# A change to a kernel

A Trainium2 kernel in raw Bass. Each change is traced through the code before it is run; then its result is given, and at the end why.

## The inputs

The reference program's inputs, by name, type and shape:

~~~text
x: float32 [64, 64, 256]
ctx_1024: float32 [64, 256, 256]
mask_Bx1x1xS2_bk0: bool [64, 1, 1, 256]
L0_xattn_Wq: float32 [256, 256]
L0_xattn_Wk: float32 [256, 256]
L0_xattn_Wv: float32 [256, 256]
L0_xattn_Wo: float32 [256, 256]
L0_xattn_rel_bias: float32 [16, 32]
L0_attn_norm_g: float32 [256]
L0_attn_norm_b: float32 [256]
L0_attn_Wq: float32 [256, 1024]
L0_attn_Wkv: float32 [256, 2048]
L0_attn_q_scale: float32 [64]
L0_attn_k_scale: float32 [64]
L0_attn_null_kv: float32 [16, 4, 64]
L0_attn_Wout: float32 [1024, 256]
L0_ffn_wi: float32 [1024, 256]
L0_ffn_bi: float32 [1024]
L0_ffn_wo: float32 [256, 1024]
L0_ffn_bo: float32 [256]
L0_ffn_lora_A: float32 [8, 16, 256]
L0_ffn_lora_B: float32 [8, 1024, 16]
L0_ffn_gate_w: float32 [8, 256]
L0_ffn_gate_b: float32 [8]
~~~

## The kernel

This version passes the check below. Parts that the changes do not touch are left out, as marked.

~~~python
from contextlib import ExitStack
import numpy as np
import concourse.bass as bass
from concourse import mybir
F32, F16 = mybir.dt.float32, mybir.dt.float16
I32, U8 = mybir.dt.int32, mybir.dt.uint8
ALU = mybir.AluOpType
ACT = mybir.ActivationFunctionType
AX = mybir.AxisListType.X
P = 128
B, TQ, TK, D = 64, 64, 256, 256
BU = P // TQ
UNITS = B // BU
KD = D // P
XH, XD = 16, D // 16
XPAIRS = XH // 2
XTILES = BU * XPAIRS
NBUCKET, DIAGS = 32, TQ + TK
AH, AD, NNULL = 16, 64, 2
INNER = AH * AD
AK = TQ + NNULL
APAIRS = AH // 2
FF, E, R = 1024, 8, 16
FC = FF // P
# ... lines 25 to 30 stand in the diff
PV_LAG = 2
S_BUFS, PT_BUFS = TURN_LAG + 1, PV_LAG + 1
SLOTS = range(-14, 2 * (XTILES + TURN_LAG + PV_LAG))
SLOT = dict(
# ... lines 35 to 38 left out
    pe_f_second=(15, 24), pe_f_y=(41,),
    act_x_copy_k=(-14, -14), act_x_copy_turned=(-13,), act_x_spread_q=(-10,), act_x_copy_v=(-3, 6),
    act_f_copy_turned=(-9,), act_a_copy_turned=(-13, -10), act_a_copy_k=(-7, -7), act_a_copy_q=(-1, -1),
# ... lines 42 to 48 stand in the diff
    dve_a_softmax_end=(21, 21), dve_a_split_pv=(38, 41), dve_f_logits=(2,), dve_f_route=(3,),
# ... lines 50 to 62 stand in the diff
    a_kept=1, a_stats=4, a_rstd=4, a_normed=2, a_turned=2, a_turned_copied=1, ax_split=2, an_split=2, aq_done=2, ak_done=2,
    av_done=2, aq_copied=2, ak_copied=2, av_copied=4, a_squared=4, a_sumsq=2, a_len=4, a_unit=2,
    aq_turned=2, aq_spread=2, ak_turned=2, ak_placed=2, as_done=4, as_biased=4, a_soft=10,
# ... lines 66 to 70 left out
ONCE = ("consts", "rel_loaded", "first_consts", "table_stored", "table_loaded", "set_pe", "set_act", "set_dve", "set_pool",
        "half", "staged0", "staged1", "split_hi", "split_lo")
def constants():
    r = np.arange(DIAGS) - (TQ - 1)
# ... lines 75 to 79 left out
    q = np.arange(TQ)[:, None]
    col = np.concatenate([NNULL + np.arange(TQ), np.arange(NNULL)])[None, :]
    dist = -np.abs(col - (q + NNULL)).astype(np.float32)
    alibi = slopes[None, :, None] * dist[:, None, :]
    alibi = np.where((col > q + NNULL)[:, None, :], np.float32(-MASKED), alibi)
    alibi = np.tile(alibi, (BU, 1, 1)).astype(np.float32)
# ... lines 86 to 95 left out
def build(nc, io, out):
    with ExitStack() as ctx:
        def sb(name, shape, dt=F32):
            return ctx.enter_context(nc.sbuf_tensor(name, shape, dt))
        def bank(name):
            return ctx.enter_context(nc.psum_tensor(name, [P, 512], F32))
        sem = {n: ctx.enter_context(nc.semaphore(n)) for n in (*PER_UNIT, *ONCE)}
        def at(name, u, k):
            return u * PER_UNIT[name] + k
        def seen(u):
            return not isinstance(u, int) or u >= 0
        def lone(eng, name, u, k):
            value = at(name, u, k)
            if not isinstance(value, int):
                value = eng.to_reg(value)
                eng.wait_ge(sem["consts"], 16)
            return value
        def split(name, shape):
            return sb(name, [shape[0], 2, *shape[1:]], F16)
# ... lines 115 to 119 left out
        f_bi, f_bis = sb("f_bi", [BIAS_ROWS, 2 * P]), sb("f_bis", [BIAS_ROWS, 2 * P], F16)
        f_chunk = sb("f_chunk", [BIAS_ROWS, 4, P], F16)
# ... lines 122 to 127 left out
        reltab = sb("reltab", [XH, DIAGS])
        bias = sb("bias", [P, XPAIRS, TK])
        nulls = sb("nulls", [AH * NNULL, AD])
# ... lines 131 to 142 stand in the diff
        o_half, o_sum = sb("o_half", [P, KD, BU, TQ]), sb("o_sum", [P, KD, BU, TQ])
        oT = split("oT", [P, KD, BU, TQ])
        x1 = sb("x1", [P, D])
# ... lines 146 to 156 left out
        akT = sb("akT", [P, APAIRS, BU, AK])
        av = sb("av", [AK, BU, INNER])
# ... lines 159 to 172 left out
        ps_s = [bank("ps_s0"), bank("ps_s1")]
# ... lines 174 to 182 left out
        def due(name, s):
            return [n for n, slot in enumerate(SLOT[name]) if slot == s]
        def last_user(t, bufs):
            return XTILES - 1 - (XTILES - 1 - t) % bufs
        def steps(eng, step):
            for i in range(3):
                step(i, True, i >= 1, i >= 2)
            with eng.Fori(3, UNITS - 1) as i:
                step(i, True, True, True)
            for i in range(UNITS - 1, UNITS + 2):
                step(i, i < UNITS, i - 1 < UNITS, True)
# ... lines 194 to 205 left out
        def _(sp):
            def load(u):
                if seen(u - 1):
                    sp.wait_ge(sem["x_normed"], lone(sp, "x_normed", u - 1, 1))
                if seen(u - 1):
                    sp.wait_ge(sem["x_kept"], lone(sp, "x_kept", u - 1, 1))
# ... lines 212 to 224 stand in the diff
            const.n = 0
            def piece(n):
                if n >= 2:
                    sp.wait_ge(sem["split_lo"], n - 1)
                name, first, cols, _ = pieces[n]
                src = io[name][:, first:first + cols].rearrange("(c p) n -> p c n", p=P)
                to = staged(n)[0].rearrange("p (c n) -> p c n", n=cols)
                sp.dma_start(to, src).then_inc(sem["staged1" if n % 2 else "staged0"], 16)
# ... lines 233 to 238 stand in the diff
            sp.dma_start(parity_down[:], io["c_parity_down"]).then_inc(sem["first_consts"], 16)
            sp.dma_start(parity[:], io["c_parity"]).then_inc(sem["first_consts"], 16)
            sp.wait_ge(sem["set_dve"], 1)
            sp.dma_start(table_ap, reltab[:].unsqueeze(1).broadcast_to([XH, TQ, DIAGS]))\
# ... lines 243 to 245 left out
            sp.wait_ge(sem["table_stored"], 16)
            for h2 in range(2):
                src = bass.AP(table_ap.tensor, h2 * TQ * DIAGS + TQ - 1,
                              [[DIAGS - 1, TQ], [2 * TQ * DIAGS, XPAIRS], [1, TK]])
                sp.dma_start(bias[h2 * TQ:(h2 + 1) * TQ, :, :], src).then_inc(sem["table_loaded"], 16)
            const(nulls[:], io["null_k"])
            const(av[TQ:AK, 0, :], io["null_v"])
            const(av[TQ:AK, 1, :], io["null_v"])
            sp.wait_ge(sem["half"], 2)
            const(f_bi[0:4, :], io["f_bi"])
            const(f_bi[32:BIAS_ROWS, :], io["f_bi"])
            const(f_chunk[:], io["c_chunk"])
            const(f_bo2[:], io["f_bo"].partition_broadcast(P))
            const(f_gb[:], io["f_gb"].partition_broadcast(P))
            const(lower[:], io["c_lower"])
            const(a_g[:], io["a_g"])
            const(a_b[:], io["a_b"])
            for h2 in range(2):
                const(a_qs[h2 * AD:(h2 + 1) * AD, :], io["a_qs"])
                const(a_ks[h2 * AD:(h2 + 1) * AD, :], io["a_ks"])
# ... lines 266 to 273 stand in the diff
                if do_f:
                    u = i - 2
                    sp.wait_ge(sem["out_ready"], lone(sp, "out_ready", u, 1))
                    sp.dma_start(out[bass.ts(u, P), :], f_out[:]).then_inc(sem["out_stored"], 16)
            steps(sp, step)
            sp.wait_ge(sem["out_stored"], 16 * UNITS)
        ALL_CONST = 16 * N_CONST
        @block.tensor
        def _(pe):
            mm, turn = nc.tensor.matmul, nc.tensor.transpose
            def mm3(to, left, right, start, stop, **flags):
                mm(to, left(0), right(0), start=start, stop=False, **flags)
                mm(to, left(0), right(1), start=False, stop=False, **flags)
                return mm(to, left(1), right(0), start=False, stop=stop, **flags)
            def setup_table():
                pe.wait_ge(sem["rel_loaded"], 32)
                mm(ps_s[0][0:XH, 0:DIAGS], relT[:], onehot[:], start=True, stop=True)\
# ... lines 291 to 298 left out
            def x_k(u, g):
                if isinstance(u, int) and u == 0:
# ... lines 301 to 303 left out
                if seen(u - 1):
                    pe.wait_ge(sem["biased"], at("biased", u - 1, XTILES - 1 + g))
# ... lines 306 to 308 left out
                last.then_inc(sem["k_done"], 1)
            def x_v(u, n):
                if isinstance(u, int) and u == 0:
                    pe.wait_ge(sem["split_lo"], 2)
                if seen(u - 1):
                    pe.wait_ge(sem["probs_copied"], at("probs_copied", u - 1, XTILES - 1 + n))
                for j in range(2):
                    t = 2 * n + j
                    for c in range(KD):
                        last = mm3(ps_t[n][:, j * D:(j + 1) * D],
                                   lambda k: ctxS[:, k, c, t * P:(t + 1) * P],
                                   lambda k: wv[:, k, c, :], c == 0, c == KD - 1)
                last.then_inc(sem["v_done"], 1)
# ... lines 322 to 328 left out
            def x_q(u):
                if isinstance(u, int) and u == 0:
                    pe.wait_ge(sem["split_lo"], 3)
                pe.wait_ge(sem["x_turned_copied"], at("x_turned_copied", u, 2))
                for g in range(KD):
                    for c in range(KD):
                        last = mm3(ps_o[:, 256 + g * P:256 + (g + 1) * P],
                                   lambda k: wq[:, k, c, g * P:(g + 1) * P], lambda k: xnT[:, k, c, :],
                                   c == 0, c == KD - 1)
# ... lines 338 to 352 stand in the diff
                    pe.wait_ge(sem["v_copied"], at("v_copied", u, t + 1))
                else:
                    pe.wait_ge(sem["probs_copied"], at("probs_copied", u, t - 1))
                for c in range(2):
                    last = turn(ps_t[t % 2][:, c * P:(c + 1) * P], S[:, t % S_BUFS, c * P:(c + 1) * P], ident[:])
                last.then_inc(sem["probs_turned"], 1)
            def x_pv(u, t):
                b, pair = t // XPAIRS, t % XPAIRS
                g, p4 = pair // 4, pair % 4
                pe.wait_ge(sem["probs_copied"], at("probs_copied", u, t + 1))
                if t == 0:
                    pe.wait_ge(sem["v_copied"], at("v_copied", u, 2))
                o = ps_o[32 * p4:32 * p4 + 32, (g * BU + b) * P:(g * BU + b + 1) * P]
                for c in range(2):
                    last = mm(o, v[:, 2 * b + c, pair * 32:(pair + 1) * 32], pT[:, t % PT_BUFS, c, :],
                              start=(c == 0), stop=(c == 1))
                last.then_inc(sem["pv_done"], 1)
            def x_out(u):
                pe.wait_ge(sem["merged"], at("merged", u, 2))
                for g in range(KD):
                    last = mm3(ps_o[:, 0:D], lambda k: oT[:, k, g].rearrange("p b q -> p (b q)"),
# ... lines 374 to 412 left out
            def a_turn_kq(u, which, n):
# ... lines 414 to 419 left out
                for j in range(4):
                    pair = 4 * n + j
# ... lines 422 to 473 left out
            def f_turn_z(u):
                pe.wait_ge(sem["z_routed"], at("z_routed", u, 3))
                pe.wait_ge(sem["z_copied"], at("z_copied", u, 1))
                for n, m in enumerate((0, 2)):
                    last = turn(ps_f[:, n * P:(n + 1) * P], zr[:, m].rearrange("p e r -> p (e r)"), ident[:])
                last.then_inc(sem["z_turned"], 1)
            def f_first(u, n):
# ... lines 481 to 484 left out
                mm(ps_f[:], f_bis[:, n * P:(n + 1) * P], f_chunk[:].rearrange("k j t -> k (j t)"),
                   start=True, stop=False, skip_group_check=True)
                for j in range(4):
                    f = (4 * n + j) * P
                    for c in range(KD):
                        mm3(ps_f[:, j * P:(j + 1) * P], lambda k: f_wi[:, k, c, f:f + P],
                            lambda k: fT[:, k, c, :], False, False, skip_group_check=True)
                    last = mm3(ps_f[:, j * P:(j + 1) * P], lambda k: f_loraB[:, k, f:f + P],
                               lambda k: zT[:, k, 0, :], False, False, skip_group_check=True)
                last.then_inc(sem["hid_first"], 1)
            def f_second(u, n):
                pe.wait_ge(sem["relu_done"], at("relu_done", u, n + 1))
                for j in range(4):
                    f = (4 * n + j) * P
                    last = mm3(ps_f[:, j * P:(j + 1) * P], lambda k: f_loraB[:, k, f:f + P],
                               lambda k: zT[:, k, 1, :], False, j == 3, skip_group_check=True)
                last.then_inc(sem["hid_second"], 1)
            def f_y(u):
                pe.wait_ge(sem["hid_split"], at("hid_split", u, 2))
                for c in range(FC):
                    last = mm3(ps_f[:, 0:D], lambda k: hT[:, k, c, :], lambda k: f_wo[:, k, c, :],
                               c == 0, c == FC - 1)
# ... lines 507 to 512 stand in the diff
                    setup_nulls()
                    pe.wait_ge(sem["split_lo"], len(pieces))
                    pe.wait_ge(sem["set_dve"], 7)
                for s in SLOTS:
                    if do_x:
# ... lines 518 to 522 left out
                    if do_x:
# ... lines 524 to 530 left out
                    if do_x:
# ... lines 532 to 566 left out
                    if do_x:
# ... lines 568 to 570 left out
                        if s % 2 == 1 and 0 <= t - TURN_LAG < XTILES:
# ... lines 572 to 576 left out
        def _(act):
            go = nc.scalar.activation
            def setup_nulls():
                act.wait_ge(sem["consts"], ALL_CONST)
                act.wait_ge(sem["set_pe"], 2)
                src = ps_a[0][0:AD, 0:AH * NNULL].rearrange("d (pair h n) -> d h pair n", h=2, n=NNULL)
                for h2 in range(2):
                    for b in range(BU):
                        last = go(akT[h2 * AD:(h2 + 1) * AD, :, b, TQ:AK], src[:, h2], ACT.Copy)
                last.then_inc(sem["set_act"], 1)
            def split_hi(n):
                act.wait_ge(sem["staged1" if n % 2 else "staged0"], 16 * (n // 2 + 1))
                src, hi, _ = staged(n)
                go(hi, src, ACT.Copy, scale=UP).then_inc(sem["split_hi"], 1)
            def x_split_ctx(u):
                act.wait_ge(sem["ctx_loaded"], at("ctx_loaded", u, 16))
                if seen(u - 1):
                    act.wait_ge(sem["v_done"], at("v_done", u - 1, 2))
                go(ctxS[:, 0].rearrange("p c n -> p (c n)"), ctxT[:].rearrange("p c b k -> p (c b k)"),
                   ACT.Copy).then_inc(sem["ctx_split"], 1)
            def x_copy_turned(u):
                act.wait_ge(sem["x_turned"], at("x_turned", u, 1))
                go(xnT[:, 0].rearrange("p c t -> p (c t)"), ps_o[:, 0:2 * P], ACT.Copy)\
                    .then_inc(sem["x_turned_copied"], 1)
# ... lines 601 to 614 stand in the diff
                              scale=parity_down[:, h2:h2 + 1])
                last.then_inc(sem["q_hi"], 1)
            def x_exp(u, t):
                act.wait_ge(sem["biased"], at("biased", u, t + 1))
                go(S[:, t % S_BUFS, :], S[:, t % S_BUFS, :], ACT.Exp, bias=x_nmx[:, t:t + 1], scale=-1.0,
# ... lines 620 to 628 left out
            def x_copy_v(u, n):
                if n == 0:
                    if seen(u - 1):
                        act.wait_ge(sem["pv_done"], at("pv_done", u - 1, XTILES))
                act.wait_ge(sem["v_done"], at("v_done", u, n + 1))
                go(v[:, 2 * n:2 * n + 2, :].rearrange("p t d -> p (t d)"), ps_t[n][:], ACT.Copy,
                   scale=DOWN).then_inc(sem["v_copied"], 1)
            def x_merge(u):
                act.wait_ge(sem["pv_done"], at("pv_done", u, XTILES))
                if seen(u - 1):
                    act.wait_ge(sem["merge_b"], at("merge_b", u - 1, 2))
                o = ps_o[:].rearrange("p (g b h q) -> p g b h q", g=KD, b=BU, h=2)
                go(o_half[:].rearrange("p g b q -> p (g b) q"),
                   o.rearrange("p g b h q -> p (g b) h q")[:, :, 0, :],
                   ACT.Copy, scale=parity[:, 0:1]).then_inc(sem["merge_a"], 1)
# ... lines 644 to 648 left out
            def a_copy_turned(u, n):
# ... lines 650 to 655 left out
                else:
                    if seen(u - 1):
                        act.wait_ge(sem["aq_done"], at("aq_done", u - 1, 2))
                    for c in range(KD):
                        last = go(a_nT[:, c, :], ps_a[0][:, (2 + c) * P:(3 + c) * P], ACT.Identity,
                                  bias=a_b[:, c:c + 1], scale=a_g[:, c:c + 1])
# ... lines 662 to 665 left out
            def a_copy_raw(u, which, n):
# ... lines 667 to 671 left out
                go(a_raw[:, which, 8 * n:8 * n + 8, :].rearrange("p h d -> p (h d)"),
                   ps_a[1 - n][:], ACT.Copy, scale=DOWN).then_inc(sem[copied], 1)
                if seen(u - 1) and n == 0:
                    act.wait_ge(sem["a_sumsq"], at("a_sumsq", u - 1, which + 1))
                go(a_sq[:, which, 8 * n:8 * n + 8, :].rearrange("p h d -> p (h d)"),
                   ps_a[1 - n][:], ACT.Square, scale=DOWN).then_inc(sem["a_squared"], 1)
            def a_copy_v(u, n):
# ... lines 679 to 682 left out
                for b in range(BU):
                    go(av[0:TQ, b, n * 512:(n + 1) * 512], ps_a[1 - n][b * TQ:(b + 1) * TQ, :],
                       ACT.Copy, scale=DOWN).then_inc(sem["av_copied"], 1)
            def a_exp(u, half):
                act.wait_ge(sem["a_soft"], at("a_soft", u, 2 * half + 2))
# ... lines 688 to 731 left out
            def a_spread(u, n):
# ... lines 733 to 736 left out
                for h2 in range(2):
                    rows = slice(h2 * AD, (h2 + 1) * AD)
# ... lines 739 to 741 left out
            def step(i, do_x, do_a, do_f):
                ua, uf = i - 1, i - 2
                ahead = do_x and not (isinstance(i, int) and i + 1 >= UNITS)
# ... lines 745 to 807 left out
        def _(dve):
            tt, ts, stt = nc.vector.tensor_tensor, nc.vector.tensor_scalar, nc.vector.scalar_tensor_tensor
            def setup_table():
                dve.wait_ge(sem["set_pe"], 1)
                nc.vector.tensor_copy(reltab[:], ps_s[0][0:XH, 0:DIAGS]).then_inc(sem["set_dve"], 1)
            def setup():
                dve.wait_ge(sem["consts"], ALL_CONST)
                tt(a_qk[:], a_qs[:], a_ks[:], ALU.mult).then_inc(sem["set_dve"], 1)
                dve.wait_ge(sem["set_dve"], 2)
                ts(a_qk[:], a_qk[:], 8.0, None, ALU.mult).then_inc(sem["set_dve"], 1)
# ... lines 818 to 820 left out
                ts(f_bo2[:], f_bo2[:], 2.0, None, ALU.mult).then_inc(sem["set_dve"], 1)
                ts(f_bis[:], f_bi[:], UP, None, ALU.mult).then_inc(sem["set_dve"], 1)
# ... lines 823 to 825 left out
            def split_lo(n):
                dve.wait_ge(sem["split_hi"], n + 1)
                src, hi, lo = staged(n)
                stt(lo, src, UP, hi, ALU.mult, ALU.subtract).then_inc(sem["split_lo"], 1)
            def stats(u, src, st, mv, name, k):
                nc.vector.bn_stats(st, src).then_inc(sem[name], 1)
                dve.wait_ge(sem[name], lone(dve, name, u, 2 * k + 1))
                nc.vector.bn_aggr(mv, st).then_inc(sem[name], 1)
            def norm(src, dst, mv, rs):
                return ts(dst, src, mv[:, 0:1], rs[:, 1:2], ALU.subtract, ALU.mult)
# ... lines 836 to 843 left out
            def rest(to, of, less):
                return tt(to, of, less, ALU.subtract)
# ... lines 846 to 849 left out
            def x_spread_q(u):
                dve.wait_ge(sem["q_hi"], at("q_hi", u, 1))
                q = ps_o[:, 256:512].rearrange("p (n q) -> p n q", q=TQ)
                for h2 in range(2):
                    hi, lo = (qT[:, k, :, :, h2].rearrange("p g b q -> p (g b) q") for k in range(2))
                    last = stt(lo, q, parity_down[:, h2:h2 + 1], hi, ALU.mult, ALU.subtract)
                last.then_inc(sem["q_spread"], 1)
            def x_split_k(u, g):
                dve.wait_ge(sem["k_hi"], at("k_hi", u, g + 1))
                hi, lo = (kT[:, k, g].rearrange("p b k -> p (b k)") for k in range(2))
                stt(lo, ps_s[g][:], DOWN, hi, ALU.mult, ALU.subtract).then_inc(sem["k_copied"], 1)
# ... lines 861 to 874 stand in the diff
                dve.wait_ge(sem["exp_done"], at("exp_done", u, t + 1))
                nc.vector.reciprocal(x_inv[:, t:t + 1], x_sum[:, t:t + 1]).then_inc(sem["recip_done"], 1)
                dve.wait_ge(sem["recip_done"], at("recip_done", u, t + 1))
                ts(S[:, t % S_BUFS, :], S[:, t % S_BUFS, :], x_inv[:, t:t + 1], None, ALU.mult)\
                    .then_inc(sem["probs_ready"], 1)
            def x_merge(u):
                dve.wait_ge(sem["merge_a"], at("merge_a", u, 1))
                o = ps_o[:].rearrange("p (g b h q) -> p g b h q", g=KD, b=BU, h=2)
                for g in range(KD):
                    stt(o_sum[:, g], o[:, g, :, 1, :], parity[:, 1:2], o_half[:, g], ALU.mult, ALU.add)\
# ... lines 885 to 887 left out
            def x_residual(u):
# ... lines 889 to 894 left out
                stt(x1[:], ps_o[:, 0:D], DOWN, x_res[:], ALU.mult, ALU.add).then_inc(sem["x1_ready"], 1)
# ... lines 896 to 925 left out
            def a_place_keys(u, n):
# ... lines 927 to 930 left out
                nc.vector.tensor_copy(
                    akT[:, 4 * n:4 * n + 4, :, 0:TQ],
                    ps_a[1 - n][:].rearrange("p (j b t) -> p j b t", j=4, b=BU)).then_inc(sem["ak_placed"], 1)
            def a_bias(u, n):
# ... lines 935 to 938 left out
                tt(aS[:, 4 * n:4 * n + 4, :], ps_a[(n + 1) % 2][:, 0:4 * AK].rearrange("p (h k) -> p h k", h=4),
                   alibi[:, 4 * n:4 * n + 4, :], ALU.add).then_inc(sem["as_biased"], 1)
            def a_softmax_top(u, part):
                h = slice(8 * part, 8 * part + 8)
                dve.wait_ge(sem["as_biased"], at("as_biased", u, 2 * part + 2))
                nc.vector.tensor_reduce(a_mx[:, h], aS[:, h, :], AX, ALU.max).then_inc(sem["a_soft"], 1)
                dve.wait_ge(sem["a_soft"], at("a_soft", u, 2 * part + 1))
                tt(aS[:, h, :], aS[:, h, :], a_mx[:, h].unsqueeze(2).broadcast_to([P, 8, AK]), ALU.subtract)\
                    .then_inc(sem["a_soft"], 1)
            def a_softmax_end(u, part):
                h = slice(8 * part, 8 * part + 8)
                dve.wait_ge(sem["a_exp"], at("a_exp", u, part + 1))
                nc.vector.tensor_reduce(a_sum[:, h], aS[:, h, :], AX, ALU.add).then_inc(sem["a_soft"], 1)
                dve.wait_ge(sem["a_soft"], at("a_soft", u, 4 + 3 * part + 1))
                nc.vector.reciprocal(a_sum[:, h], a_sum[:, h]).then_inc(sem["a_soft"], 1)
                dve.wait_ge(sem["a_soft"], at("a_soft", u, 4 + 3 * part + 2))
# ... lines 955 to 960 left out
            def a_residual(u):
# ... lines 962 to 967 left out
                stt(x2[:], ps_a[1][:, 0:D], DOWN, a_res[:], ALU.mult, ALU.add).then_inc(sem["x2_ready"], 1)
# ... lines 969 to 984 left out
            def f_logits(u):
# ... lines 986 to 988 left out
                ts(z[:, 0:P], ps_f[:, 0:P], DOWN, None, ALU.mult).then_inc(sem["z_copied"], 1)
                stt(g_s[:], ps_f[:, P:P + E], DOWN, f_gb[:], ALU.mult, ALU.add).then_inc(sem["route"], 1)
# ... lines 991 to 993 left out
            def f_route(u):
# ... lines 995 to 997 left out
                ts(g_s[:], g_e[:], g_1[:, 2:3], None, ALU.mult).then_inc(sem["route"], 1)
# ... lines 999 to 1002 left out
                tt(g_eq[:], other, mine, ALU.is_equal).then_inc(sem["route"], 1)
                dve.wait_ge(sem["route"], at("route", u, 5))
                tt(g_eq[:], g_eq[:], lower[:], ALU.mult).then_inc(sem["route"], 1)
                dve.wait_ge(sem["route"], at("route", u, 6))
                tt(g_gt[:], g_gt[:], g_eq[:], ALU.add).then_inc(sem["route"], 1)
                dve.wait_ge(sem["route"], at("route", u, 7))
                nc.vector.tensor_reduce(g_rank[:], g_gt[:], AX, ALU.add).then_inc(sem["route"], 1)
# ... lines 1010 to 1020 left out
                for n in range(2):
                    tt(zr[:, n], zs, g_sel[:, n, :].unsqueeze(2).broadcast_to([P, E, R]), ALU.mult)\
                        .then_inc(sem["z_routed"], 1)
                dve.wait_ge(sem["z_routed"], at("z_routed", u, 2))
                tt(zr[:, 2], zr[:, 1], zr[:, 0], ALU.subtract).then_inc(sem["z_routed"], 1)
            def f_second(u, n):
                dve.wait_ge(sem["hid_second"], at("hid_second", u, n + 1))
                h = f_h[:, 4 * n:4 * n + 4, :].rearrange("p c t -> p (c t)")
                stt(h, ps_f[:], 0.0, h, ALU.max, ALU.add).then_inc(sem["hid_ready"], 1)
            def f_split_hid(u, n):
                dve.wait_ge(sem["hid_hi"], at("hid_hi", u, n + 1))
                c = slice(4 * n, 4 * n + 4)
                stt(hT[:, 1, c, :], f_h[:, c, :], DOWN, hT[:, 0, c, :], ALU.mult, ALU.subtract)\
                    .then_inc(sem["hid_split"], 1)
            def f_final(u):
# ... lines 1036 to 1038 left out
                stt(f_out[:], ps_f[:, 0:D], DOWN, f_bo2[:], ALU.mult, ALU.add).then_inc(sem["y_sum"], 1)
                dve.wait_ge(sem["y_sum"], at("y_sum", u, 1))
                dve.wait_ge(sem["f_kept"], at("f_kept", u, 1))
                stt(f_out[:], f_out[:], g_1[:, 3:4], f_res[:], ALU.mult, ALU.add)\
                    .then_inc(sem["out_ready"], 1)
            setup_table()
            x_stats(0)
            split_lo(0)
            x_norm(0)
# ... lines 1048 to 1053 stand in the diff
                for s in SLOTS:
                    if do_a:
                        for n in due("dve_x_residual", s):
                            x_residual(ua)
                    if do_x:
                        for n in due("dve_x_split_turned", s):
                            x_split_turned(i)
                        for n in due("dve_x_split_k", s):
# ... lines 1062 to 1064 left out
                    if do_f:
                        for n in due("dve_a_residual", s):
# ... lines 1067 to 1113 left out
                    if ahead:
# ... lines 1115 to 1118 left out
                    if do_x:
                        t = s // 2
                        if s % 2 == 0 and 0 <= t < XTILES:
                            x_bias(i, t)
                        if s % 2 == 1 and 0 <= t - 1 < XTILES:
                            x_scale(i, t - 1)
                if isinstance(i, int) and i == 0:
                    setup()
                if do_x:
                    x_merge(i)
            steps(dve, step)
        @block.gpsimd
        def _(pool):
            tt, ts = nc.gpsimd.tensor_tensor, nc.gpsimd.tensor_scalar
            def setup():
# ... lines 1134 to 1148 stand in the diff
                ts(rs[:, 0:1], mv[:, 1:2], EPS, None, ALU.add).then_inc(sem[done], 1)
                pool.wait_ge(sem[done], lone(pool, done, u, 2 * k + 1))
                tt(rs[:, 1:2], rs[:, 0:1], half[:, 0:1], ALU.pow).then_inc(sem[done], 1)
            def x_rstd(u):
                if seen(u - 1):
                    pool.wait_ge(sem["x_normed"], lone(pool, "x_normed", u - 1, 1))
                rstd(u, x_mv, x_rs, "x_stats", "x_rstd", 0)
            def x_split_ctx(u):
                pool.wait_ge(sem["ctx_split"], lone(pool, "ctx_split", u, 1))
                tt(ctxS[:, 1].rearrange("p c n -> p (c n)"), ctxT[:].rearrange("p c b k -> p (c b k)"),
                   ctxS[:, 0].rearrange("p c n -> p (c n)"), ALU.subtract).then_inc(sem["ctx_split"], 1)
            def x_keep(u):
                pool.wait_ge(sem["x_loaded"], lone(pool, "x_loaded", u, 16))
                if seen(u - 1):
                    pool.wait_ge(sem["x1_ready"], lone(pool, "x1_ready", u - 1, 1))
                pool.tensor_copy(x_res[:], x_ld[:]).then_inc(sem["x_kept"], 1)
# ... lines 1165 to 1181 stand in the diff
                rstd(u, a_mv[:, k], a_rs[:, k], "a_stats", "a_rstd", k)
            def a_keep(u):
                pool.wait_ge(sem["x1_ready"], lone(pool, "x1_ready", u, 1))
                if seen(u - 1):
                    pool.wait_ge(sem["x2_ready"], lone(pool, "x2_ready", u - 1, 1))
                pool.tensor_copy(a_res[:], x1[:]).then_inc(sem["a_kept"], 1)
            def a_length(u, which):
                pool.wait_ge(sem["a_sumsq"], lone(pool, "a_sumsq", u, which + 1))
                if seen(u - 1):
                    pool.wait_ge(sem["a_unit"], lone(pool, "a_unit", u - 1, which + 1))
                ln = a_len[:, which, :]
                ts(ln, ln, 1e-24, None, ALU.max).then_inc(sem["a_len"], 1)
                pool.wait_ge(sem["a_len"], lone(pool, "a_len", u, 2 * which + 1))
                tt(ln, ln, half[:, 0:AH], ALU.pow).then_inc(sem["a_len"], 1)
            def f_keep(u):
                pool.wait_ge(sem["x2_ready"], lone(pool, "x2_ready", u, 1))
                if seen(u - 1):
                    pool.wait_ge(sem["out_ready"], lone(pool, "out_ready", u - 1, 1))
                pool.tensor_copy(f_res[:], x2[:]).then_inc(sem["f_kept"], 1)
            def f_rstd(u):
                if seen(u - 1):
                    pool.wait_ge(sem["f_normed"], lone(pool, "f_normed", u - 1, 1))
                rstd(u, f_mv, f_rs, "f_stats", "f_rstd", 0)
            setup()
            x_rstd(0)
# ... lines 1207 to 1215 stand in the diff
                for s in SLOTS:
                    if do_f:
                        for n in due("pool_f_rstd", s):
# ... lines 1219 to 1224 left out
                    if do_x:
                        for n in due("pool_x_keep", s):
                            if not (isinstance(i, int) and i == 0):
                                x_keep(i)
                    if do_a:
                        for n in due("pool_a_keep", s):
                            a_keep(ua)
# ... lines 1232 to 1240 stand in the diff
                        for n in due("pool_x_mask", s):
# ... lines 1242 to 1249 stand in the diff
def kernel(**inputs):
    import concourse.bacc as bacc
    from concourse.bass_utils import run_bass_kernel_spmd
# ... lines 1253 to 1256 left out
    arrays = dict(
        x=a["x"].reshape(B * TQ, D),
        ctxT=a["ctx_1024"].reshape(UNITS, BU, TK, KD, P).transpose(0, 4, 3, 1, 2).reshape(UNITS * P, KD * BU * TK),
        mask=a["mask_Bx1x1xS2_bk0"].reshape(UNITS, BU * TK).view(np.int32),
# ... lines 1261 to 1275 left out
    io = {k: nc.dram_tensor("in_" + k, val.shape, mybir.dt.from_np(val.dtype), kind="ExternalInput").ap()
          for k, val in arrays.items()}
    out = nc.dram_tensor("out", [B * TQ, D], F32, kind="ExternalOutput").ap()
# ... lines 1279 to 1281 left out
~~~

## The check

Each version is built for the chip and then run in the instruction-level simulator with its race detector on. The run must end, and the outputs must be finite and agree with the reference within bounds. A version can fail by a data race, a semaphore race, a deadlock, NaN or inf, wrong values, a read of memory that it has not written, or a refusal by the build. The simulator fills memory that was never written with NaN and refuses most reads of bytes that still belong to an earlier tile.

## Change 1, to the kernel above

~~~diff
--- before.py
+++ after.py
@@ -25,6 +25,8 @@
 BIAS_ROWS = 36
 EPS = 1e-5
 MASKED = float(2.0 ** 100)
+KEEP = 65504.0
+MASK_ROW = 96
 BIG = 3.0e38
 UP, DOWN = 2.0 ** 8, 2.0 ** -8
 TURN_LAG = 3
@@ -42,7 +44,7 @@
     act_a_copy_v=(5, 7), act_a_spread=(12, 12), act_a_exp=(17, 21), act_a_copy_probs=(22, 22, 22, 22),
     act_a_copy_pv=(38, 38), act_f_exp=(-3,), act_f_copy_z=(4,), act_f_relu=(8, 19), act_f_split_hid=(21, 28),
     act_x_split_ctx=(17,),
-    dve_x_residual=(-12,), dve_x_split_turned=(-9,), dve_a_residual=(-9,), dve_x_split_k=(-13, -3),
+    dve_x_residual=(-12,), dve_x_split_turned=(-9,), dve_a_residual=(-9,), dve_x_split_k=(-13, -12),
     dve_x_spread_q=(-5,), dve_f_stats=(-7,), dve_a_stats=(-11, -10), dve_f_norm=(-6,), dve_a_norm=(-11, -8),
     dve_f_split_turned=(-3,), dve_a_split_turned=(-8, 0), dve_a_lengths=(2, 4), dve_a_unit=(8, 10),
     dve_a_place_keys=(10, 12), dve_a_bias=(17, 17, 18, 20), dve_a_softmax_top=(17, 21),
@@ -50,13 +52,13 @@
     dve_f_split_z=(6,), dve_f_second=(15, 21), dve_f_split_hid=(27, 36), dve_f_final=(41,), dve_x_stats=(-7,),
     dve_x_norm=(33,),
     pool_f_rstd=(6,), pool_a_rstd=(-1, 0), pool_a_length=(22, 29), pool_x_keep=(-5,), pool_a_keep=(16,),
-    pool_f_keep=(1,), pool_x_bias_second=(6, 6), pool_x_bias_first=(31, 39), pool_x_rstd=(35,),
-    pool_x_mask=(16,), pool_x_split_ctx=(40,),
+    pool_f_keep=(1,), pool_x_rstd=(35,), pool_x_mask=(16,), pool_x_split_ctx=(40,),
 )
 PER_UNIT = dict(
     x_loaded=16, ctx_loaded=16, mask_loaded=16, out_stored=16,
     x_stats=2, x_rstd=2, x_normed=1, x_kept=1, x_turned=1, x_turned_copied=2, ctx_split=2, q_done=1,
-    q_hi=1, q_spread=1, k_done=2, k_hi=2, k_copied=2, v_done=2, v_copied=2, mask_scaled=1, bias_masked=4,
+    q_hi=1, q_spread=1, k_done=2, k_hi=2, k_copied=2, v_done=2, v_copied=2, mask_scaled=1, mask_stacked=16,
+    k_stacked=16 * 12, q_stacked=16 * 12,
     scores_done=XTILES, biased=XTILES, exp_done=XTILES, recip_done=XTILES, probs_ready=XTILES,
     probs_turned=XTILES, probs_copied=XTILES, pv_done=XTILES, merge_a=1, merge_b=2, merged=2, xo_done=1,
     x1_ready=1,
@@ -131,12 +133,13 @@
         null_sq = sb("null_sq", [AH * NNULL, AD])
         null_len, half = sb("null_len", [AH * NNULL, 2]), sb("half", [P, 2 * AH])
         x_ld, x_res, x_n = sb("x_ld", [P, D]), sb("x_res", [P, D]), sb("x_n", [P, D])
-        ctxT, mask32, negm = sb("ctxT", [P, KD, BU, TK]), sb("mask32", [P, BU * TK // 4], I32), sb("negm", [P, BU, TK])
+        ctxT, mask32, negm = sb("ctxT", [P, KD, BU, TK]), sb("mask32", [32, BU * TK // 4], I32), sb("negm", [32, BU * TK], F16)
         x_st, x_mv, x_rs = sb("x_st", [P, 6]), sb("x_mv", [P, 2]), sb("x_rs", [P, 2])
         ctxS, xnT = split("ctxS", [P, KD, BU * TK]), split("xnT", [P, KD, P])
         qT = split("qT", [P, KD, BU, 2, TQ])
         kT, v = split("kT", [P, KD, BU, TK]), sb("v", [P, BU * 2, D])
-        bm = sb("bm", [P, BU, XPAIRS, TK])
+        qst = sb("qst", [P, XPAIRS, BU, 2 * TQ], F16)
+        kst = sb("kst", [P, XPAIRS, BU, TK], F16)
         S = sb("S", [P, S_BUFS, TK])
         x_nmx, x_sum, x_inv = sb("x_nmx", [P, XTILES]), sb("x_sum", [P, XTILES]), sb("x_inv", [P, XTILES])
         pT = sb("pT", [P, PT_BUFS, 2, P])
@@ -212,13 +215,34 @@
                 sp.dma_start(x_ld[:], io["x"][bass.ts(u, P), :]).then_inc(sem["x_loaded"], 16)
                 if seen(u - 1):
                     sp.wait_ge(sem["mask_scaled"], lone(sp, "mask_scaled", u - 1, 1))
-                sp.dma_start(mask32[:], io["mask"][bass.ts(u, 1), :].broadcast_to([P, BU * TK // 4])).then_inc(sem["mask_loaded"], 16)
+                sp.dma_start(mask32[:], io["mask"][bass.ts(u, 1), :].broadcast_to([32, BU * TK // 4])).then_inc(sem["mask_loaded"], 16)
+            def load_ctx(u):
                 if seen(u - 1):
                     sp.wait_ge(sem["ctx_split"], lone(sp, "ctx_split", u - 1, 2))
                 if seen(u - 1):
                     sp.wait_ge(sem["v_done"], lone(sp, "v_done", u - 1, 2))
                 sp.dma_start(ctxT[:].rearrange("p c b k -> p (c b k)"),
                              io["ctxT"][bass.ts(u, P), :]).then_inc(sem["ctx_loaded"], 16)
+            def stack_mask(u):
+                sp.wait_ge(sem["mask_scaled"], lone(sp, "mask_scaled", u, 1))
+                if seen(u - 1):
+                    sp.wait_ge(sem["scores_done"], lone(sp, "scores_done", u - 1, XTILES))
+                sp.dma_start(kst[MASK_ROW:P].rearrange("p n b k -> p n (b k)"),
+                             negm[:].unsqueeze(1).broadcast_to([32, XPAIRS, BU * TK])).then_inc(sem["mask_stacked"], 16)
+            def stack_k(u):
+                sp.wait_ge(sem["k_copied"], lone(sp, "k_copied", u, 2))
+                for j, part in enumerate((0, 1, 0)):
+                    for p4 in range(4):
+                        sp.dma_start(kst[32 * j:32 * j + 32, p4:XPAIRS:4].rearrange("p g b k -> p g (b k)"),
+                                     kT[32 * p4:32 * p4 + 32, part].rearrange("p g b k -> p g (b k)"))\
+                            .then_inc(sem["k_stacked"], 16)
+            def stack_q(u):
+                sp.wait_ge(sem["q_spread"], lone(sp, "q_spread", u, 1))
+                for j, part in enumerate((0, 0, 1)):
+                    for p4 in range(4):
+                        sp.dma_start(qst[32 * j:32 * j + 32, p4:XPAIRS:4].rearrange("p g b m -> p g (b m)"),
+                                     qT[32 * p4:32 * p4 + 32, part].rearrange("p g b h q -> p g (b h q)"))\
+                            .then_inc(sem["q_stacked"], 16)
             def const(dst, src):
                 sp.dma_start(dst, src).then_inc(sem["consts"], 16)
                 const.n += 1
@@ -233,6 +257,7 @@
             sp.dma_start(relT[:], io["relT"]).then_inc(sem["rel_loaded"], 16)
             sp.dma_start(onehot[:], io["c_onehot"]).then_inc(sem["rel_loaded"], 16)
             load(0)
+            load_ctx(0)
             piece(0)
             piece(1)
             sp.dma_start(ident[:], io["c_ident"]).then_inc(sem["first_consts"], 16)
@@ -266,8 +291,16 @@
             const(alibi[:], io["c_alibi"])
             assert const.n == N_CONST
             def step(i, do_x, do_a, do_f):
-                if do_x and not (isinstance(i, int) and i + 1 >= UNITS):
+                if do_x:
+                    stack_mask(i)
+                    stack_k(i)
+                ahead = do_x and not (isinstance(i, int) and i + 1 >= UNITS)
+                if ahead:
                     load(i + 1)
+                if do_x:
+                    stack_q(i)
+                if ahead:
+                    load_ctx(i + 1)
                 if isinstance(i, int) and i == 0:
                     for n in range(X_PIECES, len(pieces)):
                         piece(n)
@@ -338,15 +371,15 @@
                 last.then_inc(sem["q_done"], 1)
             def x_scores(u, t):
                 b, pair = t // XPAIRS, t % XPAIRS
-                g, p4 = pair // 4, pair % 4
                 if t == 0:
-                    pe.wait_ge(sem["q_spread"], at("q_spread", u, 1))
+                    pe.wait_ge(sem["mask_stacked"], at("mask_stacked", u, 16))
+                    pe.wait_ge(sem["k_stacked"], at("k_stacked", u, 16 * 12))
+                    pe.wait_ge(sem["q_stacked"], at("q_stacked", u, 16 * 12))
                     pe.wait_ge(sem["k_copied"], at("k_copied", u, 2))
                 elif t >= 2:
                     pe.wait_ge(sem["biased"], at("biased", u, t - 1))
-                rows = slice(32 * p4, 32 * p4 + 32)
-                mm3(ps_s[t % 2][:, 0:TK], lambda k: qT[rows, k, g, b].rearrange("p h q -> p (h q)"),
-                    lambda k: kT[rows, k, g, b, :], True, True).then_inc(sem["scores_done"], 1)
+                mm(ps_s[t % 2][:, 0:TK], qst[:, pair, b, :], kst[:, pair, b, :], start=True, stop=True)\
+                    .then_inc(sem["scores_done"], 1)
             def x_turn_probs(u, t):
                 pe.wait_ge(sem["probs_ready"], at("probs_ready", u, t + 1))
                 if t < 2:
@@ -507,6 +540,7 @@
                 last.then_inc(sem["y_done"], 1)
             setup_table()
             pe.wait_ge(sem["first_consts"], 48)
+            pe.wait_ge(sem["half"], 3)
             def step(i, do_x, do_a, do_f):
                 ua, uf = i - 1, i - 2
                 if isinstance(i, int) and i == 1:
@@ -601,14 +635,14 @@
             def x_copy_k(u, g):
                 if g == 0:
                     if seen(u - 1):
-                        act.wait_ge(sem["scores_done"], at("scores_done", u - 1, XTILES))
+                        act.wait_ge(sem["k_stacked"], at("k_stacked", u - 1, 16 * 12))
                 act.wait_ge(sem["k_done"], at("k_done", u, g + 1))
                 go(kT[:, 0, g].rearrange("p b k -> p (b k)"), ps_s[g][:], ACT.Copy, scale=DOWN)\
                     .then_inc(sem["k_hi"], 1)
             def x_spread_q(u):
                 act.wait_ge(sem["q_done"], at("q_done", u, 1))
                 if seen(u - 1):
-                    act.wait_ge(sem["scores_done"], at("scores_done", u - 1, XTILES))
+                    act.wait_ge(sem["q_stacked"], at("q_stacked", u - 1, 16 * 12))
                 q = ps_o[:, 256:512].rearrange("p (n q) -> p n q", q=TQ)
                 for h2 in range(2):
                     last = go(qT[:, 0, :, :, h2].rearrange("p g b q -> p (g b) q"), q, ACT.Copy,
@@ -861,14 +895,12 @@
             def x_bias(u, t):
                 b, pair = t // XPAIRS, t % XPAIRS
                 dve.wait_ge(sem["scores_done"], lone(dve, "scores_done", u, t + 1))
-                if pair % (XPAIRS // 2) == 0:
-                    dve.wait_ge(sem["bias_masked"], lone(dve, "bias_masked", u, t // (XPAIRS // 2) + 1))
                 if t >= S_BUFS:
                     dve.wait_ge(sem["probs_turned"], lone(dve, "probs_turned", u, t - S_BUFS + 1))
                 elif seen(u - 1):
                     dve.wait_ge(sem["probs_turned"], lone(dve, "probs_turned", u - 1, last_user(t, S_BUFS) + 1))
                 nc.vector.tensor_tensor_reduce(
-                    out=S[:, t % S_BUFS, :], in0=ps_s[t % 2][:, 0:TK], in1=bm[:, b, pair, :], scale=-1.0,
+                    out=S[:, t % S_BUFS, :], in0=ps_s[t % 2][:, 0:TK], in1=bias[:, pair, :], scale=-1.0,
                     scalar=BIG, op0=ALU.add, op1=ALU.min, accum_out=x_nmx[:, t:t + 1])\
                     .then_inc(sem["biased"], 1)
             def x_scale(u, t):
@@ -1048,6 +1080,7 @@
             for n in range(1, X_PIECES):
                 split_lo(n)
             dve.wait_ge(sem["first_consts"], 48)
+            dve.wait_ge(sem["table_loaded"], 32)
             def step(i, do_x, do_a, do_f):
                 ua, uf = i - 1, i - 2
                 ahead = do_x and not (isinstance(i, int) and i + 1 >= UNITS)
@@ -1134,15 +1167,17 @@
                 pool.memset(half[:], -0.5).then_inc(sem["half"], 1)
                 pool.memset(f_bi[:], 0.0).then_inc(sem["half"], 1)
                 pool.wait_ge(sem["half"], 2)
+                pool.memset(qst[MASK_ROW:P], KEEP).then_inc(sem["half"], 1)
+                pool.wait_ge(sem["half"], 3)
             def setup_nulls():
                 pool.wait_ge(sem["consts"], ALL_CONST)
                 tt(null_sq[:], nulls[:], nulls[:], ALU.mult).then_inc(sem["set_pool"], 1)
                 pool.memset(qz[:], 0.0).then_inc(sem["set_pool"], 1)
                 pool.wait_ge(sem["set_dve"], 4)
                 ts(null_len[:, 1:2], null_len[:, 0:1], 1e-24, None, ALU.max).then_inc(sem["half"], 1)
-                pool.wait_ge(sem["half"], 3)
+                pool.wait_ge(sem["half"], 4)
                 tt(null_len[:, 1:2], null_len[:, 1:2], half[0:32, 0:1], ALU.pow).then_inc(sem["half"], 1)
-                pool.wait_ge(sem["half"], 4)
+                pool.wait_ge(sem["half"], 5)
                 ts(nulls[:], nulls[:], null_len[:, 1:2], None, ALU.mult).then_inc(sem["set_pool"], 1)
             def rstd(u, mv, rs, stats, done, k):
                 pool.wait_ge(sem[stats], lone(pool, stats, u, 2 * k + 2))
@@ -1165,17 +1200,8 @@
             def x_mask(u):
                 pool.wait_ge(sem["mask_loaded"], lone(pool, "mask_loaded", u, 16))
                 if seen(u - 1):
-                    pool.wait_ge(sem["bias_masked"], lone(pool, "bias_masked", u - 1, 4))
-                ts(negm[:].rearrange("p b k -> p (b k)"), mask32[:].bitcast(U8), MASKED, -MASKED, ALU.mult, ALU.add).then_inc(sem["mask_scaled"], 1)
-            def x_bias(u, n):
-                half_pairs = XPAIRS // 2
-                b, pairs = n // 2, slice(n % 2 * half_pairs, (n % 2 + 1) * half_pairs)
-                if n == 0:
-                    pool.wait_ge(sem["mask_scaled"], lone(pool, "mask_scaled", u, 1))
-                if seen(u - 1):
-                    pool.wait_ge(sem["biased"], lone(pool, "biased", u - 1, half_pairs * (n + 1)))
-                tt(bm[:, b, pairs], bias[:, pairs], negm[:, b, :].unsqueeze(1).broadcast_to([P, half_pairs, TK]),
-                   ALU.add).then_inc(sem["bias_masked"], 1)
+                    pool.wait_ge(sem["mask_stacked"], lone(pool, "mask_stacked", u - 1, 16))
+                ts(negm[:], mask32[:].bitcast(U8), KEEP, -KEEP, ALU.mult, ALU.add).then_inc(sem["mask_scaled"], 1)
             def a_rstd(u, k):
                 if seen(u - 1):
                     pool.wait_ge(sem["a_normed"], lone(pool, "a_normed", u - 1, k + 1))
@@ -1207,9 +1233,6 @@
             x_split_ctx(0)
             x_keep(0)
             x_mask(0)
-            pool.wait_ge(sem["table_loaded"], 32)
-            x_bias(0, 0)
-            x_bias(0, 1)
             def step(i, do_x, do_a, do_f):
                 ua, uf = i - 1, i - 2
                 ahead = do_x and not (isinstance(i, int) and i + 1 >= UNITS)
@@ -1232,9 +1255,6 @@
                     if do_f:
                         for n in due("pool_f_keep", s):
                             f_keep(uf)
-                    if do_x:
-                        for n in due("pool_x_bias_second", s):
-                            x_bias(i, 2 + n)
                     if ahead:
                         for n in due("pool_x_rstd", s):
                             x_rstd(i + 1)
@@ -1242,8 +1262,6 @@
                             x_mask(i + 1)
                         for n in due("pool_x_split_ctx", s):
                             x_split_ctx(i + 1)
-                        for n in due("pool_x_bias_first", s):
-                            x_bias(i + 1, n)
                 if isinstance(i, int) and i == 0:
                     setup_nulls()
             steps(pool, step)
~~~

### Trace

1. The diff, in order.
 - Constants: KEEP = 65504 and MASK_ROW = 96 are added.
 - SLOT: the second `dve_x_split_k` moves from -3 to -12, and the pool bias slots go.
 - PER_UNIT: `bias_masked` goes; `mask_stacked=16`, `k_stacked=192` and `q_stacked=192` come.
 - Buffers: mask32 and negm shrink to 32 partitions, negm becomes F16, bm goes, qst and kst come.
 - SP: load is cut into load and load_ctx, with stack_mask, stack_k and stack_q added and the step reordered.
 - PE: x_scores becomes one K=128 matmul with new waits, plus a wait on half 3.
 - ACT: two WAR waits change.
 - DVE: x_bias reads bias, with a new `table_loaded` wait.
 - Pool: a qst memset, half counts moved by one, x_mask rewritten, x_bias removed.

2. Space. bm took 2*8*256*4 = 16384 bytes per partition. qst takes 8*2*128*2 = 4096 and kst 8*2*256*2 = 8192. The total falls.

3. Which bytes feed the new matmul? kst rows 0..95 come from `for j, part in enumerate((0, 1, 0))`, and `p4:XPAIRS:4` gives pairs p4 and p4+4, that is g = 0 and 1. Source rows `32 * p4` match the old `rows`. For pair 5: p4 = 1, g = 1, from kT[32:64, part, 1]. q uses parts (0, 0, 1), so the three blocks are q0k0, q0k1 and q1k0, exactly the old mm3 terms. Shapes are [32, 2, 512] to [32, 2, 512] for k and [32, 2, 256] to [32, 2, 256] for q. The (h q) flattening gives the 128 columns. All are F16, so no DMA casts, and the partitions stay in dim 0, as the Trainium skill's DMA page requires.

4. Rows 96..127. qst is set by `pool.memset(qst[MASK_ROW:P], KEEP)`; kst by stack_mask, [32, 8, 512] from negm with a zero-step source dim. A DMA source may repeat. Every row 0..127 of both tensors has a writer before the first read, provided the waits hold.

5. Are the mask numbers sound? Mask 1 gives 65504 - 65504 = 0; mask 0 gives -65504, finite in F16. The 32 rows sum to -32*65504² ≈ -1.37e11, finite in fp32. Exp of that minus the row maximum is 0. In a wholly masked row the fp32 step near 2^37 is thousands, so scores of ordinary size vanish and the row is uniform, as with 2^100. The old negm path in `bm` is replaced once, not doubled, since in1 is plain `bias[:, pair, :]`.

6. Matmul operands: stationary [128, 128], moving [128, 256], both F16, output 256 fp32 columns in one bank. Legal, and start and stop close a single group.

7. half: memset 1, memset 2, wait 2, qst memset 3, wait 3. setup_nulls: ts makes 4, `wait_ge 4`, pow makes 5, `wait_ge 5`. PE waits 3, and SP's wait for 2 still covers the f_bi memset. The counts agree.

8. RAW on kst and qst. k_stacked gets 12 DMAs * 16 = 192, and the waits ask for the full total: 192 for u = 0, 384 for u = 1, 6144 for u = 31. Could later increments fill an earlier wait? stack_k(u+1) waits for k_copied(u+1), which needs ACT's x_copy_k(u+1, 0), and that first waits for k_stacked of u. q is the same through x_spread_q. For mask_stacked, SP waits for all `scores_done` of u first. Shared semaphores therefore never mix units.

9. WAR. stack_mask(u) waits for `scores_done` u-1 at XTILES, and stack_k and stack_q follow on the same SP stream, so kst and qst are free. kT hi is guarded by the k_stacked wait on ACT; the DVE lo write follows k_hi. qT is alike through q_hi. negm: x_mask waits for mask_stacked u-1. mask32: load waits for mask_scaled u-1.

10. PE lost its direct `q_spread` wait. Does ps_o[:, 256:512] lose its guard before x_pv? q_stacked needs the DMAs issued after SP's wait on q_spread, which follows q_hi, so both readers are finished. The `k_copied` wait remains for the ps_s banks. Closed.

11. Bias. SP writes bias by two DMAs, total 32, and DVE now waits for `table_loaded` 32 before step 0. Before that SP waits for set_dve 1 and table_stored; DVE has run setup_table by then, and split_lo for the first pieces comes before the wait. Lines 243 to 245 are left out; what SP does there cannot be read. No printed cycle.

12. Deadlock in steady state. SP: stack_mask(i), stack_k(i), load(i+1), stack_q(i), load_ctx(i+1). DVE's x_stats(i+1) stands at slot -7 and needs load(i+1). Does load(i+1) wait on DVE past -7? stack_k needs k_copied 2, now issued at slots -13 and -12; at the old -3 this would have been a cycle. load needs x_normed(i), issued at slot 33 of the previous step, and x_kept(i), whose pool op needs x1_ready(i-1) from DVE slot -12. It closes. stack_q needs q_spread at slot -5, after x_stats, and SP reaches it after load. It closes.

13. DVE at -12 needs k_hi 2; ACT's two copies both sit at -14, so ACT asks for k_done 2 before anything later. PE's x_k slots are left out; x_k itself waits on biased of the previous unit, issued in the previous step. PE reaches scores t = 0 only after stack_q. load_ctx waits for v_done(i, 2); SP has nothing left then that PE's x_v needs.

14. Ends. i = 0: the seen() guards drop all u-1 waits; mask_scaled(0) comes from the pool prologue, and the remaining pieces now also follow stack_q(0). i = 31: the stacks run, load and load_ctx do not. i = 32, 33: no stacks, and nobody waits for any. Middle trips use register values, on SP and Pool through lone.

15. Removed pool waits: x_bias waited on biased and mask_scaled only for bm. x_split_ctx, x_keep and x_rstd each carry their own waits. No printed access leaned on them.

16. No fault is found. The riskiest new access is the DMA read of kT and qT beside the next unit's overwrite, closed by the ACT waits on k_stacked and q_stacked; the riskiest ordering is load(i+1) against x_stats, closed by the move to -12. The left-out PE slots keep a small chance of a hang. The forecast is a pass.

Verdict before the run: it passes the check (chance of passing: 84 in 100).

### Result

The version passed the check.

## Why change 1 passed

A near version failed with a data race:

~~~text
RaceCondition: Serialization hazard (Pool instruction with Q7 core 6 writing SBUF partitions 96-111 then Pool instruction with Q7 core 0 writing SBUF partitions 96-111): the earlier instruction is Pool instruction #5 and engine Pool is only synchronized with Pool instructions through #4 when the current instruction issues; two Q7 cores both reading, or both writing, the same 16 SBUF partitions at the same time can corrupt data and hang the Pool engine (seen on trn2 hardware). Make the Pool engine wait for the earlier instruction's completion before it issues the current one.
Earlier instruction:
[cut]
~~~

From that version to this one:

~~~diff
--- before.py
+++ after.py
@@ -217,4 +217,5 @@
                     sp.wait_ge(sem["mask_scaled"], lone(sp, "mask_scaled", u - 1, 1))
                 sp.dma_start(mask32[:], io["mask"][bass.ts(u, 1), :].broadcast_to([32, BU * TK // 4])).then_inc(sem["mask_loaded"], 16)
+            def load_ctx(u):
                 if seen(u - 1):
                     sp.wait_ge(sem["ctx_split"], lone(sp, "ctx_split", u - 1, 2))
@@ -257,4 +258,5 @@
             sp.dma_start(onehot[:], io["c_onehot"]).then_inc(sem["rel_loaded"], 16)
             load(0)
+            load_ctx(0)
             piece(0)
             piece(1)
@@ -293,7 +295,11 @@
                     stack_mask(i)
                     stack_k(i)
+                ahead = do_x and not (isinstance(i, int) and i + 1 >= UNITS)
+                if ahead:
+                    load(i + 1)
+                if do_x:
                     stack_q(i)
-                if do_x and not (isinstance(i, int) and i + 1 >= UNITS):
-                    load(i + 1)
+                if ahead:
+                    load_ctx(i + 1)
                 if isinstance(i, int) and i == 0:
                     for n in range(X_PIECES, len(pieces)):
@@ -535,4 +541,5 @@
             setup_table()
             pe.wait_ge(sem["first_consts"], 48)
+            pe.wait_ge(sem["half"], 3)
             def step(i, do_x, do_a, do_f):
                 ua, uf = i - 1, i - 2
@@ -1160,4 +1167,5 @@
                 pool.memset(half[:], -0.5).then_inc(sem["half"], 1)
                 pool.memset(f_bi[:], 0.0).then_inc(sem["half"], 1)
+                pool.wait_ge(sem["half"], 2)
                 pool.memset(qst[MASK_ROW:P], KEEP).then_inc(sem["half"], 1)
                 pool.wait_ge(sem["half"], 3)
~~~

The change adds a third Pool memset, `pool.memset(qst[MASK_ROW:P], KEEP)`. The first, `pool.memset(half[:], -0.5)`, starts at partition 0 and covers 128 partitions, so core 6 writes partitions 96-111. The new one starts at partition 96, so its core 0 writes those same partitions. The buffers differ, yet two Q7 cores work on one group of 16 partitions.

`pool.wait_ge(sem["half"], 2)`, placed before the new memset, keeps this right: the value 2 needs both earlier memsets complete. The near version lacked that line and issued the three memsets in a row, waiting only for 3 afterwards. Its message names core 6, then core 0, both writing 96-111, with Pool synchronized only through #4 while the earlier instruction is #5. The instructions themselves are cut. The pair is likely the memsets of half and qst, since f_bi has only 36 rows from partition 0 and cannot reach 96.

The deciding rule, no two cores writing the same 16 partitions at once, comes from the message. The Trainium skill's GPSIMD page supplies the ground: consecutive Pool instructions are no barrier between Q7 cores.

The trace in hindsight. The forecast was right, but the trace never tested the Q7 core overlap. Step 7 read "memset 1, memset 2, wait 2, qst memset 3, wait 3" as counting alone; the numbers are right, while the wait's role in separating cores was missed. Steps 8 to 10 and 12 closed the stacking and ordering risks from printed waits.

Step 15 is false where it says "x_bias waited on biased and mask_scaled only for bm": the `mask_scaled` wait guarded the read of negm, which x_mask writes. Its conclusion stands, since stack_mask now carries that wait.

Steps 11 and 13 rested partly on left-out lines, which they admitted; the pass settles the simulator's doubt about a hang there. Chip behaviour was not run.

To carry over. When a Pool instruction starting at a nonzero partition is added behind others, map each one's Q7 cores from its own start partition and find a completion wait between any two where different cores touch the same 16 partitions, even in different buffers.
